# A change to a kernel

A Trainium2 kernel in raw Bass. Each change is traced through the code before it is run; then its result is given, and at the end why.

## The inputs

The reference program's inputs, by name, type and shape:

~~~text
x: float32 [1250, 768]
src: int32 [20000]
dst: int32 [20000]
edge_type_34: int32 [20000]
L0_gnn_W1: float32 [768, 768]
L0_gnn_b1: float32 [768]
L0_gnn_W2: float32 [768, 768]
L0_gnn_b2: float32 [768]
L1_gnn_W_rel: float32 [34, 768, 768]
L1_gnn_W_root: float32 [768, 768]
L1_gnn_b_rgcn: float32 [768]
L1_gnn_W_gcn: float32 [768, 768]
L1_gnn_b_gcn: float32 [768]
L2_gnn_W1: float32 [768, 768]
L2_gnn_att_src1: float32 [768]
L2_gnn_att_dst1: float32 [768]
L2_gnn_b1: float32 [768]
L2_gnn_W2: float32 [768, 768]
L2_gnn_att_src2: float32 [768]
L2_gnn_att_dst2: float32 [768]
L2_gnn_b2: float32 [768]
L3_gnn_W: float32 [768, 768]
L3_gnn_b: float32 [768]
~~~

## The kernel

This version passes the check below. Parts that the changes do not touch are left out, as marked.

~~~python
from contextlib import ExitStack
import concourse.bass as bass
from concourse import mybir
P = 128
F32 = mybir.dt.float32
F32R = mybir.dt.float32r
I32 = mybir.dt.int32
U16 = mybir.dt.uint16
BF16 = mybir.dt.bfloat16
ALU = mybir.AluOpType
ACT = mybir.ActivationFunctionType
AX = mybir.AxisListType
ds = bass.ds
FAR = 1.0e30
EPS = 1.0e-5
SLOPE = 0.2
QUAD = 4
class EdgeSems:
    def __init__(self, sem):
        self.pads = sem("pre_pads")
        self.const = sem("pre_const")
        self.zeros = sem("pre_zeros")
        self.rows = sem("pre_rows")
        self.rows2 = sem("pre_rows2")
        self.floats = sem("pre_floats")
        self.turned = sem("pre_turned")
# ... lines 27 to 36 left out
        self.recs = sem("pre_recs")
        self.rec_ready = sem("pre_rec_ready")
        self.rec_copy = sem("pre_rec_copy")
        self.chain = sem("pre_chain")
class AdjSems:
    def __init__(self, sem):
# ... lines 43 to 46 left out
        self.turned = sem("adj_turned")
        self.copied = sem("adj_copied")
        self.inv = sem("adj_inv")
        self.root = sem("adj_root")
        self.dinv = sem("adj_dinv")
# ... lines 52 to 58 stand in the diff
        self.act = sem("ln0_act")
        self.chain = sem("ln0_chain")
class RelSems:
    def __init__(self, sem):
        self.addr = sem("rel_addr")
# ... lines 64 to 69 stand in the diff
        self.mm = sem("rel_mm")
        self.ybuf = sem("rel_ybuf")
        self.yout = sem("rel_yout")
        self.stored = sem("rel_stored")
class SumSems:
    def __init__(self, sem):
        self.bias = sem("sum_bias")
        self.copied = sem("sum_copied")
        self.turned = sem("sum_turned")
# ... lines 79 to 82 left out
        self.ylow = sem("sum_ylow")
        self.ymm = sem("sum_ymm")
        self.ofree = sem("sum_ofree")
# ... lines 86 to 90 left out
        self.turned = sem(f"{name}_turned")
# ... lines 92 to 97 left out
        self.chain = sem(f"{name}_chain")
# ... lines 99 to 101 left out
        self.copied, self.turned, self.high, self.low, self.mm, self.ohigh, self.ofree = sems
        self.first, self.last = first, first + tiles
class Aggregation:
    def __init__(self, sem, name, sems, first, tiles, residual, normed, attention):
        self.high, self.low, self.mm, self.ofree = sems
        self.first, self.last = first, first + tiles
        self.bias = sem(f"{name}_bias")
# ... lines 109 to 118 left out
def gnn_stack(nc, A, out):
    x, src, dst, rel = A["x"], A["src"], A["dst"], A["edge_type_34"]
    N, D = x.shape
    E = src.shape[0]
    NR = A["L1_gnn_W_rel"].shape[0]
    KB = D // P
    KG = KB // 2
    HF = D // 2
    NT = -(-N // P)
    NP = NT * P
    EC = -(-E // P)
    ECP = -(-(EC + QUAD - 1) // QUAD) * QUAD
    EFULL = E // P
    ELAST = E - EFULL * P
    CH = NR + (E - 1) // P
    CH += CH % 2
    RC = CH + 1
    YROWS = ECP * P + P
    LASTROWS = N - (NT - 1) * P
    assert D % (2 * P) == 0 and NT % 2 == 0 and NR % 2 == 0 and KB == 6 and ELAST > 0
    x_state = nc.dram_tensor("x_state", (NP, D), F32).ap()
    h_table = nc.dram_tensor("h_table", (NP, D), F32).ap()
    records = nc.dram_tensor("records", (P * RC, 2), I32).ap()
    messages = nc.dram_tensor("messages", (YROWS, D), F32).ap()
    inv_table = nc.dram_tensor("inv_table", (NP * NR, 1), F32).ap()
    with ExitStack() as ctx:
        def sb(name, shape, dt):
            return ctx.enter_context(nc.sbuf_tensor(name, shape, dt))
        def sem(name):
            return ctx.enter_context(nc.semaphore(name))
        adj = sb("adj", [P, NT, NP], U16)
        h_act = sb("h_act", [P, NT, D], F32)
        xw = sb("xw", [P, 2, NT, D], F32R)
        w_a = sb("w_a", [P, 2, KB, D], F32R)
# ... lines 153 to 160 stand in the diff
        ident_bf = sb("ident_bf", [P, P], BF16)
        ones_r = sb("ones_r", [P, 2], F32R)
        consts = sb("consts", [P, 3], F32)
# ... lines 164 to 176 stand in the diff
        ctl_col = sb("ctl_col", [1, NT], I32)
        deg = sb("deg", [P, NT], F32)
        dinv = sb("dinv", [P, NT], F32)
        att = sb("att", [P, 2, NT], F32)
        att_two = sb("att_two", [P, 2, 1], F32)
        seg_max = sb("seg_max", [P, 2, NT], F32)
        stats = sb("stats", [P, 2, 6], F32)
        mv = sb("mv", [P, 5], F32)
        att_s, att_d = att[:, 0, :], att[:, 1, :]
        w_edge = w_index[:].bitcast(F32)
# ... lines 187 to 192 left out
        y_part = xw[:, :, 0:QUAD, :]
# ... lines 194 to 199 left out
        eq_tile = h_flat[:, 0:NT * ECP].rearrange("p (t j) -> p t j", t=NT)
        eq_work = h_flat[:, NT * ECP:2 * NT * ECP].rearrange("p (t j) -> p t j", t=NT)
        ohw = P + NP + NR
        oh = h_flat[:, n_eq:n_eq + ohw].bitcast(BF16).rearrange("p (u n) -> p u n", u=2)
        adj_t = rows_flat[:, 0:NP]
        logit = [rows_flat[:, g * (NP // 2):(g + 1) * (NP // 2)].rearrange("p (s d) -> p s d", d=P) for g in range(2)]
# ... lines 206 to 213 stand in the diff
        agg_flat = agg_w[:].rearrange("p a s d -> p (a s d)")
        zero_rows = agg_flat.bitcast(F32)[:, 0:3 * D].rearrange("p (r d) -> p r d", d=D)
        stage_a = rows_flat[:, 0:3 * P].bitcast(I32).rearrange("p (a n) -> p a n", a=3)
        stage_b = rows_flat[0:32, 3 * P:6 * P].bitcast(I32).rearrange("p (a n) -> p a n", a=3)
# ... lines 218 to 225 left out
        before = h_flat[:, work0 + 3 * ECP:work0 + 3 * ECP + P]
        ps = ctx.enter_context(nc.psum_tensor("ps", [P, 8, 512], F32))
# ... lines 228 to 233 left out
        def acc_out(u):
            return ps[:, 2 + 2 * u:4 + 2 * u, 0:HF]
        def halves(ap):
            return ap.rearrange("p (h n) -> p h n", h=2)
        LIST = ["L0a", "L0b"] + ["rel"] * NR + ["root", "L1", "L2a", "L2b", "L3"]
        w_no = {n: LIST.index(n) for n in ("L0a", "L0b", "rel", "root", "L1", "L2a", "L2b", "L3")}
        w_land = [sem(f"w_land{h}") for h in range(2)]
# ... lines 241 to 251 stand in the diff
        t_sems = [sem(f"t_{n}") for n in ("copied", "turned", "high", "low", "mm", "ohigh", "ofree")]
        g_sems = [sem(f"g_{n}") for n in ("high", "low", "mm", "ofree")]
        RESID = ("L0b", "L1", "L2b", "L3")
        T = {n: Transform(t_sems, i * NT, NT) for i, n in enumerate(STAGES)}
        G = {n: Aggregation(sem, "g" + n, g_sems, i * NT, NT, n in RESID, n != "L3", n in ("L2a", "L2b"))
             for i, n in enumerate(STAGES)}
        S = {n: ScoreSems(sem, "s" + n) for n in ("L2a", "L2b")}
# ... lines 259 to 265 stand in the diff
        DENSE = {"L0a": "L0_gnn_W1", "L0b": "L0_gnn_W2", "root": "L1_gnn_W_root", "L1": "L1_gnn_W_gcn",
                 "L2a": "L2_gnn_W1", "L2b": "L2_gnn_W2", "L3": "L3_gnn_W"}
        QMAX = NT * (ECP // QUAD)
        BH = NT // 2
        def tile_pairs(eng, body):
            with eng.Fori(0, NT // 2 - 1) as i:
                for u in range(2):
                    body(2 * i + u, u, True, True)
            body(NT - 2, 0, True, False)
            body(NT - 1, 1, False, False)
# ... lines 276 to 278 left out
        def quads(eng, t):
            q0, q1 = bounds(eng, ctl_quad, t, QMAX)
            return q0, q1, eng.value_load(ctl_col[0:1, ds(t, 1)], min_val=0, max_val=EC - 1)
        def column(c0, q, q0, k, last=ECP - 1):
            return nc.s_assert_within(c0 + q * QUAD + k - q0 * QUAD, 0, last,
                                      skip_runtime_bounds_check_because="a tile's quads end within the padded columns")
        def tile_rows(ap, t):
            return ap[:, ds(t, 1), :].rearrange("p a d -> p (a d)")
# ... lines 287 to 289 left out
        def _(sp):
            for a, v in enumerate((src, dst, rel)):
                sp.dma_start(stage_a[:, a, :], v[0:P * P].rearrange("(j i) -> j i", i=P)).then_inc(pre.rows, 16)
            sp.wait_ge(pre.pads, 1)
            for a, v in enumerate((src, dst, rel)):
                sp.dma_start(stage_b[0:EFULL - P, a, :], v[P * P:EFULL * P].rearrange("(j i) -> j i", i=P))\
                  .then_inc(pre.rows2, 16)
                sp.dma_start(stage_b[EFULL - P:EFULL - P + 1, a, 0:ELAST], v[EFULL * P:E].rearrange("(j i) -> j i", j=1))\
# ... lines 298 to 312 stand in the diff
            def dense_weights(n, w):
                for h in range(2):
                    sp.wait_ge(w_low, 2 * n - 1 + h)
# ... lines 316 to 322 stand in the diff
                    sp.wait_ge(g.xout, 16 * t)
                    if n != "L3":
                        sp.wait_ge(g.norm, t)
                    sp.dma_start(xtile, x_state[ds(t * P, P), :]).then_inc(g.xin, 16)
                    sp.wait_ge(g.xadd, t + 1)
                    if n != "L3":
                        sp.dma_start(x_state[ds(t * P, P), :], xtile).then_inc(g.xout, 16)
                    elif more:
                        sp.dma_start(out[ds(t * P, P), :], xtile).then_inc(g.xout, 16)
                    else:
                        sp.dma_start(out[t * P:N, :], xtile[0:LASTROWS, :]).then_inc(g.xout, 16)
                    if n == "L0b":
                        sp.wait_ge(g.table, 16 * t)
                        sp.wait_ge(g.act, t + 1)
                        sp.dma_start(h_table[ds(t * P, P), :], tile_rows(h_act, t)).then_inc(g.table, 16)
                tile_pairs(sp, one)
                sp.wait_ge(g.xout, 16 * NT)
                if n == "L0b":
                    sp.wait_ge(g.table, 16 * NT)
            sp.wait_ge(pre.eq_done, 1)
            for h in range(2):
                half_weights(h, A[DENSE["L0a"]])
# ... lines 345 to 357 stand in the diff
            bias_row(BIAS["L0b"], G["L0b"].bias, G["L0a"].ofree, G["L0a"].last + 2)
            w_rel = A["L1_gnn_W_rel"]
            dense_weights(w_no["rel"], w_rel[0])
            residual_tiles("L0b")
            with sp.Fori(1, NR) as r:
                for h in range(2):
                    sp.wait_ge(w_low, r * 2 + (w_no["rel"] * 2 - 1 + h))
                    sp.dma_start(w_raw[:, 3 * h:3 * h + 3, :],
# ... lines 366 to 381 stand in the diff
                half_weights(h, A[DENSE["L1"]])
            bias_row(BIAS["L1"], G["L1"].bias, Q.ofree, NT + 2)
            dense_weights(w_no["L2a"], A[DENSE["L2a"]])
            residual_tiles("L1")
            for n, last, nxt in (("L2a", "L1", "L2b"), ("L2b", "L2a", "L3")):
                sp.wait_ge(G[last].ofree, G[last].last + 2)
                if n == "L2a":
                    sp.wait_ge(G[last].norm, NT)
                for k, part in enumerate(("src", "dst")):
                    a = A[f"L2_gnn_att_{part}{1 if n == 'L2a' else 2}"]
                    sp.dma_start(att_rows[k], a.rearrange("(a d) -> a d", a=1).broadcast_to([P, D])).then_inc(S[n].att_row, 16)
# ... lines 393 to 401 left out
        def _(pool):
# ... lines 403 to 414 left out
            pool.iota(node_of[:], pattern=[[P, NT]], base=0, channel_multiplier=1,
                      allow_small_or_imprecise_dtypes=True).then_inc(pre.const, 1)
            pool.iota(col_no, pattern=[[1, ECP]], base=0, channel_multiplier=0,
                      allow_small_or_imprecise_dtypes=True).then_inc(pre.const, 1)
            pool.iota(col_up, pattern=[[1, ECP]], base=1, channel_multiplier=0,
                      allow_small_or_imprecise_dtypes=True).then_inc(pre.const, 1)
            pool.iota(col_down, pattern=[[-1, ECP]], base=ECP, channel_multiplier=0,
                      allow_small_or_imprecise_dtypes=True).then_inc(pre.const, 1)
            pool.memset(w_index[:], 0).then_inc(pre.const, 1)
            pool.wait_ge(pre.const, 13)
            pool.affine_select(out=ident[:], in_=ident[:], compare_op=ALU.not_equal, fill=1.0, base=0,
                               pattern=[[-1, P]], channel_multiplier=1).then_inc(pre.const, 1)
# ... lines 427 to 433 stand in the diff
            pool.wait_ge(pre.recs, 16)
# ... lines 435 to 445 stand in the diff
                for k in range(4):
                    put(4 * i + k, k, i)
            for j in range((EC - 1) // 4 * 4, EC):
# ... lines 449 to 493 stand in the diff
            def split_high(n, slot, after, count):
                act.wait_ge(after, count)
                for h in range(2):
                    act.wait_ge(w_land[h], n * 16 + 16)
                    act.activation(w_slot[slot][:, 0, 3 * h:3 * h + 3, :], w_raw[:, 3 * h:3 * h + 3, :], ACT.Copy)\
                       .then_inc(w_high, 1)
            def turn_high(s, t, busy):
                for g in range(KG):
                    act.wait_ge(s.turned, KG * t + (g + 1))
                    if busy:
                        act.wait_ge(s.mm, KG * t + (g + 1 - KG))
                    act.activation(h_t[:, 0, 2 * g:2 * g + 2, :], turn_group(g).rearrange("p (k n) -> p k n", k=2), ACT.Copy)\
                       .then_inc(s.high, 1)
            def transform(n):
                s = T[n]
                turn_high(s, s.first, False)
                def one(t, u, more, _):
# ... lines 511 to 513 left out
                    act.activation(halves(tile_rows(xw[:, 0], t)), acc_out(u), ACT.Copy,
                                   scale=dinv[:, ds(t, 1)] if n not in S else 1.0).then_inc(s.ohigh, 1)
# ... lines 516 to 537 left out
            def agg_gat(n):
                g, s = G[n], S[n]
                act.wait_ge(T[n].ofree, T[n].last + 2)
                for k in range(2 * NT):
                    if k >= 2:
                        act.wait_ge(s.best, k - 1)
                    act.activation(pen[:, k % 2, :], adj[:, k // 2, (k % 2) * (NP // 2):(k % 2 + 1) * (NP // 2)], ACT.Relu,
                                   bias=consts[:, 1:2], scale=-FAR).then_inc(s.pen, 1)
                def weights(t, busy):
                    act.wait_ge(s.row, t + 1)
                    for k in range(2):
                        if busy:
                            act.wait_ge(g.low, 2 * t + (2 * g.first + k - 1))
                        for b in range(BH):
                            ins = act.activation(logit[k][:, b, :], score_row(t, 0), ACT.Identity,
                                                 bias=att_s[:, BH * k + b:BH * k + b + 1])
# ... lines 554 to 589 left out
            act.sem_inc(R.yout, 2)
            act.wait_ge(G["L0b"].mm, 2 * G["L0b"].last)
            turn_high(R, 0, False)
            with act.Fori(0, NR // 2) as i:
                for u in range(2):
                    r = 2 * i + u
                    c0, c1 = bounds(act, ctl_rel, r, CH)
                    split_high(r + (w_no["rel"] + 1), 1 - u, R.mm, c0 * KG)
                    with act.Fori(c0, c1) as c:
# ... lines 599 to 605 stand in the diff
                    act.wait_ge(Q.turned, KG * t + (g + 1))
                    act.wait_ge(Q.mm, KG * t)
                    act.activation(h_t[:, 0, 2 * g:2 * g + 2, :], turn_group(g).rearrange("p (k n) -> p k n", k=2), ACT.Copy)\
                       .then_inc(Q.high, 1)
# ... lines 610 to 619 stand in the diff
            split_high(w_no["L2a"], 0, T["L1"].mm, KG * T["L1"].last)
            agg_gcn("L1")
            transform("L2a")
            split_high(w_no["L2b"], 0, T["L2a"].mm, KG * T["L2a"].last)
# ... lines 624 to 630 left out
        def _(dve):
# ... lines 632 to 647 left out
            def transform(n):
# ... lines 649 to 653 left out
                if n in S:
                    dve.wait_ge(S[n].att_row, 32)
                def one(t, u, more, _):
                    if more:
                        dve.wait_ge(s.turned, KG * t + KG * s.first)
                        copy(t + 1, 1 - u)
                        turn_low(s, t + (s.first + 1))
                    dve.wait_ge(s.ohigh, t + (s.first + 1))
                    ins = dve.scalar_tensor_tensor(
                        halves(tile_rows(xw[:, 1], t)), acc_out(u), 1.0 if n in S else dinv[:, ds(t, 1)],
# ... lines 664 to 670 stand in the diff
                    ins.then_inc(s.ofree, 1)
                    if n in S:
                        dve.wait_ge(s.ofree, t + (s.first + 3))
                        dve.tensor_copy(att[:, :, ds(t, 1)], att_two[:]).then_inc(S[n].kept, 1)
# ... lines 675 to 685 stand in the diff
                dve.wait_ge(s.chain, wait_chain + 2)
                dve.wait_ge(s.stat, t + 1)
                dve.tensor_scalar(tile_rows(h_act, t), xtile, mv[:, 0:1], mv[:, 3:4], ALU.subtract, ALU.mult)\
                   .then_inc(s.norm, 1)
            def finish(n, t, u):
                g = G[n]
                dve.wait_ge(g.mm, 2 * t + 2 * (g.first + 1))
                scale = dinv[:, ds(t, 1)]
                if n in S:
# ... lines 695 to 701 stand in the diff
                    dve.wait_ge(g.ofree, t + (g.first + 3))
                    dve.sem_inc(g.norm, 1)
                    return
                dve.wait_ge(g.ofree, t + (g.first + 3))
                dve.wait_ge(g.xin, t * 16 + 16)
# ... lines 707 to 713 stand in the diff
                    for k in range(2):
                        dve.wait_ge(g.high, 2 * t + (2 * g.first + k + 1))
                        b = slice(BH * k, BH * (k + 1))
# ... lines 717 to 719 left out
                if n == STAGES[0]:
                    dve.sem_inc(g.ofree, 2)
                dve.wait_ge(g.bias, 16)
# ... lines 723 to 865 left out
            with dve.Fori(0, NT) as t:
# ... lines 867 to 869 left out
                q0, q1, c0 = quads(dve, t)
                with dve.Fori(q0, q1) as q:
                    for k in range(QUAD):
                        j = column(c0, q, q0, k)
                        o = oh[:, k % 2]
                        dve.wait_ge(C.mm, q * QUAD + (k + 1))
                        dve.tensor_scalar(o[:, 0:P], iota_n[:, ds(t * P, P)], edge[:, 1, ds(j, 1)], None, ALU.is_equal)
                        dve.tensor_scalar(o[:, P:P + NP], iota_n[:], edge[:, 0, ds(j, 1)], None, ALU.is_equal)
                        dve.tensor_scalar(o[:, P + NP:ohw], iota_n[:, 0:NR], edge[:, 2, ds(j, 1)], None, ALU.is_equal)\
                           .then_inc(C.hot, 1)
                dve.wait_ge(C.evac, t + 1)
# ... lines 881 to 894 stand in the diff
            split_low(w_no["L0b"], 0)
            agg_gcn("L0a")
            dve.wait_ge(G["L0a"].act, NT)
# ... lines 898 to 904 stand in the diff
                    c0, c1 = bounds(dve, ctl_rel, r, CH)
# ... lines 906 to 911 stand in the diff
            dve.sem_inc(Q.ylow, QUAD)
            with dve.Fori(0, NT) as t:
                dve.wait_ge(Q.turned, KG * t)
                dve.tensor_copy(rows[:, 0, :], tile_rows(h_act, t)).then_inc(Q.copied, 1)
                turn_low(Q, t)
                q0, q1, c0 = quads(dve, t)
                with dve.Fori(q0, q1) as q:
                    for k in range(QUAD):
                        j = column(c0, q, q0, k)
# ... lines 921 to 930 stand in the diff
            transform("L1")
            split_low(w_no["L2a"], 0)
            agg_gcn("L1")
            dve.wait_ge(G["L1"].act, NT)
# ... lines 935 to 937 left out
            dve.wait_ge(G["L2a"].act, NT)
# ... lines 939 to 941 left out
            dve.wait_ge(G["L2b"].act, NT)
# ... lines 943 to 945 left out
        def _(pe):
            def turn(s, tile):
                for g in range(KG):
                    for k in (2 * g, 2 * g + 1):
                        ins = pe.transpose(turn_out(k), tile[:, k * P:(k + 1) * P], ident[:])
                    ins.then_inc(s.turned, 1)
            def products(s, t, g, w, acc, stop):
                pe.wait_ge(s.low, KG * t + (g + 1))
                for k in (2 * g, 2 * g + 1):
                    for a, b in ((0, 0), (0, 1), (1, 0)):
                        for h in range(2):
                            ins = pe.matmul(acc(h), h_t[:, a, k, :], w[:, b, k, h * HF:(h + 1) * HF],
# ... lines 958 to 975 left out
            def aggregate(n):
                g = G[n]
                gat = n in S
                def rows_of_scores(t):
                    pe.wait_ge(S[n].diag, t + 1)
                    for which in range(2):
                        ins = pe.matmul(score_row(t, which), ones[:], diag[:, which * P:(which + 1) * P], start=True, stop=True)
                    ins.then_inc(S[n].row, 1)
                if gat:
                    s = S[n]
                    pe.wait_ge(s.best, 2 * NT)
                    for t in range(NT):
                        ins = pe.transpose(ps_flat[:, t * P:(t + 1) * P], low_best[:, t * P:(t + 1) * P], ident[:])
                    ins.then_inc(s.turned, 1)
                    rows_of_scores(0)
                def one(t, u, more, _):
                    if gat and more:
                        rows_of_scores(t + 1)
                    for k in range(2):
# ... lines 995 to 997 left out
                        for b in range(BH * k, BH * (k + 1)):
                            for a, c in ((0, 0), (0, 1), (1, 0)):
                                first, last = b == 0 and a == 0 and c == 0, b == NT - 1 and a == 1
                                for h in range(2):
                                    ins = pe.matmul(ps[:, 2 + 2 * u + h, 0:HF], agg_w[:, a, b, :],
                                                    xw[:, c, b, h * HF:(h + 1) * HF], start=first, stop=last,
                                                    skip_group_check=True)
                                if gat and c == 0:
                                    ins = pe.matmul(ps[:, 2 + 2 * u, HF:HF + 2], agg_w[:, a, b, :], ones_r[:],
# ... lines 1007 to 1011 left out
            for a in range(3):
                pe.transpose(ps[:, 0, a * P:(a + 1) * P], float_a[:, a, :], ident[:])
                ins = pe.transpose(ps[:, 1, a * 32:(a + 1) * 32], float_b[:, a, :], ident[0:32, 0:32])
# ... lines 1015 to 1023 left out
            pe.matmul(ps[:, 4, 64:64 + NR], ones[:], own, start=True, stop=True, skip_group_check=True).then_inc(pre.prefix, 1)
            cuts = [(0, 512), (512, 1024), (1024, NP + NR)]
            pe.wait_ge(pre.rec_ready, 1)
            pe.sem_inc(C.mm, 2)
            with pe.Fori(0, NT) as t:
                pe.wait_ge(C.self_hot, t + 1)
                pe.wait_ge(C.evac, t)
# ... lines 1031 to 1037 stand in the diff
                        pe.wait_ge(C.hot, q * QUAD + (k + 1))
                        for lo, hi in cuts:
                            ins = pe.matmul(ps_flat[:, lo:hi], oh[:, k % 2, 0:P], oh[:, k % 2, P + lo:P + hi],
                                            start=False, stop=True, skip_group_check=True)
                        ins.then_inc(C.mm, 1)
                pe.wait_ge(C.evac, t + 1)
                pe.wait_ge(C.copied, t)
                for b in range(NT):
                    ins = pe.transpose(ps_flat[:, 3 * 512 + b * P:3 * 512 + (b + 1) * P], adj_t[:, b * P:(b + 1) * P], ident[:])
                ins.then_inc(C.turned, 1)
            pe.wait_ge(C.copied, NT)
            transform("L0a")
            aggregate("L0a")
            transform("L0b")
# ... lines 1052 to 1069 stand in the diff
                        products(R, c, 2, w_slot[u], rel_acc(c), True)
            chunks = pe.value_load(ctl_rel[0:1, NR:NR + 1], min_val=1, max_val=CH)
            pe.wait_ge(R.low, chunks * KG + KG)
            pe.wait_ge(R.yout, chunks + 2)
            pe.wait_ge(w_low, 2 * (w_no["root"] + 1))
            pe.sem_inc(Q.ymm, QUAD)
            with pe.Fori(0, NT) as t:
                pe.wait_ge(Q.copied, t + 1)
                pe.wait_ge(Q.low, KG * t)
                turn(Q, rows[:, 0, :])
# ... lines 1080 to 1086 stand in the diff
                        pe.wait_ge(Q.ylow, q * QUAD + (k + 1 + QUAD))
                        for b in range(2):
                            for h in range(2):
                                ins = pe.matmul(rel_acc(t)(h), agg_w[:, 0, k, :], y_part[:, b, k, h * HF:(h + 1) * HF],
                                                start=False, stop=True, skip_group_check=True)
                        ins.then_inc(Q.ymm, 1)
# ... lines 1093 to 1115 left out
~~~

## The check

Each version is built for the chip and then run in the instruction-level simulator with its race detector on. The run must end, and the outputs must be finite and agree with the reference within bounds. A version can fail by a data race, a semaphore race, a deadlock, NaN or inf, wrong values, a read of memory that it has not written, or a refusal by the build. The simulator fills memory that was never written with NaN and refuses most reads of bytes that still belong to an earlier tile.

## Change 1, to the kernel above

~~~diff
--- before.py
+++ after.py
@@ -52,7 +52,6 @@
         self.chain = sem("adj_chain")
 class NormSems:
     def __init__(self, sem):
-        self.land = sem("ln0_land")
         self.stat = sem("ln0_stat")
         self.root = sem("ln0_root")
         self.norm = sem("ln0_norm")
@@ -64,6 +63,7 @@
         self.got = sem("rel_got")
         self.wgot = sem("rel_wgot")
         self.wkept = sem("rel_wkept")
+        self.copied = sem("rel_copied")
         self.turned = sem("rel_turned")
         self.high = sem("rel_high")
         self.low = sem("rel_low")
@@ -153,8 +153,8 @@
         w_raw = sb("w_raw", [P, KB, D], F32)
         agg_w = sb("agg_w", [P, 2, NT, P], F32R)
         h_t = sb("h_t", [P, 2, KB, P], F32R)
-        rows = sb("rows", [P, 3, D], F32)
-        bias = sb("bias", [P, D], F32)
+        rows = sb("rows", [P, 4, D], F32)
+        bias = rows[:, 3, :]
         iota_n = sb("iota_n", [P, NP], U16)
         ident = sb("ident", [P, P], F32)
         ones = sb("ones", [P, P], F32)
@@ -164,13 +164,12 @@
         node_of = sb("node_of", [P, NT], F32)
         edge = sb("edge", [P, 3, ECP], F32)
         rec_out = sb("rec_out", [P, ECP, 3], I32)
-        rec_in = sb("rec_in", [P, RC, 2], I32)
+        rec_in = sb("rec_in", [P, RC + 2, 2], I32)
         rec_stage = sb("rec_stage", [P, 4, 3], I32)
-        gather_at = sb("gather_at", [P, 1], I32)
-        scatter_at = sb("scatter_at", [P, 2], I32)
-        w_index = sb("w_index", [P, RC + 1], I32)
-        w_at = sb("w_at", [P, 1], I32)
-        w_got = sb("w_got", [P, 1], F32)
+        at_flat = rec_stage[:].rearrange("p a w -> p (a w)")
+        gather_at, w_at, scatter_at = at_flat[:, 0:1], at_flat[:, 1:2], at_flat[:, 2:4]
+        w_got = at_flat[:, 4:5].bitcast(F32)
+        w_index = sb("w_index", [P, RC + 2], I32)
         ctl_rel = sb("ctl_rel", [1, NR + 2], I32)
         ctl_half = sb("ctl_half", [1, 2], I32)
         ctl_quad = sb("ctl_quad", [1, NT + 1], I32)
@@ -206,8 +205,7 @@
         low_best = rows_flat[:, 0:NP]
         pen = rows_flat[:, NP:NP + NP // 2].bitcast(BF16).rearrange("p (u n) -> p u n", u=2)
         xtile = rows[:, 2, :]
-        att_rows = [xtile, bias[:]]
-        y_raw = [w_raw[:, 2 * b:2 * b + 2, :] for b in range(2)]
+        att_rows = [xtile, bias]
         agg_f = agg_w[:].bitcast(F32)
         self_hot = rows_flat[:, NP:NP + (NP + NR) // 2].bitcast(BF16)
         diag = rows_flat[:, NP:NP + 2 * P]
@@ -241,11 +239,12 @@
         w_high = sem("w_high")
         w_low = sem("w_low")
         pre = EdgeSems(sem)
-        x_copy, x_zero, y_zero = sem("x_copy"), sem("x_zero"), sem("y_zero")
+        x_land = [sem(f"x_land{u}") for u in range(2)]
+        x_copy, zeroed = sem("x_copy"), sem("zeroed")
         rec_slot = [sem(f"rec_slot{k}") for k in range(4)]
         rec_back = sem("rec_back")
         inv_store = sem("inv_store")
-        pool_turn, dve_turn, pe_turn = sem("pool_turn"), sem("dve_turn"), sem("pe_turn")
+        turn_taken = sem("turn_taken")
         C = AdjSems(sem)
         LN = NormSems(sem)
         STAGES = ("L0a", "L0b", "L1", "L2a", "L2b", "L3")
@@ -259,7 +258,7 @@
         R = RelSems(sem)
         y_store = [sem(f"y_store{u}") for u in range(2)]
         Q = SumSems(sem)
-        y_land = [sem(f"y_land{b}") for b in range(2)]
+        y_land = [sem(f"y_land{b}") for b in range(QUAD)]
         block = ctx.enter_context(nc.Block())
         BIAS = {"L0a": "L0_gnn_b1", "L0b": "L0_gnn_b2", "L1": "L1_gnn_b_gcn", "L2a": "L2_gnn_b1", "L2b": "L2_gnn_b2",
                 "L3": "L3_gnn_b"}
@@ -298,15 +297,15 @@
                   .then_inc(pre.rows2, 16)
             sp.dma_start(x_state[0:N, :], x).then_inc(x_copy, 16)
             sp.wait_ge(pre.zeros, 1)
-            sp.dma_start(x_state[N:NP, :], zero_rows[0:NP - N, 0, :]).then_inc(x_zero, 16)
+            sp.dma_start(x_state[N:NP, :], zero_rows[0:NP - N, 0, :]).then_inc(zeroed, 16)
             at = E
             while at < ECP * P:
                 n = min(ECP * P - at, 3 * 80)
                 sp.dma_start(messages[at:at + n, :].rearrange("(p r) d -> p r d", r=3), zero_rows[0:n // 3, :, :])\
-                  .then_inc(y_zero, 16)
+                  .then_inc(zeroed, 16)
                 at += n
             sp.wait_ge(pre.filled, 1)
-            sp.dma_start(records.rearrange("(p c) w -> p c w", p=P), rec_in[:]).then_inc(pre.recs, 16)
+            sp.dma_start(records.rearrange("(p c) w -> p c w", p=P), rec_in[:, 0:RC, :]).then_inc(pre.recs, 16)
             def half_weights(h, w):
                 sp.dma_start(w_raw[:, 3 * h:3 * h + 3, :], w[3 * h * P:3 * (h + 1) * P, :].rearrange("(k p) d -> p k d", p=P))\
                   .then_inc(w_land[h], 16)
@@ -316,7 +315,7 @@
                     half_weights(h, w)
             def bias_row(name, signal, after, count):
                 sp.wait_ge(after, count)
-                sp.dma_start(bias[:], A[name].rearrange("(a d) -> a d", a=1).broadcast_to([P, D])).then_inc(signal, 16)
+                sp.dma_start(bias, A[name].rearrange("(a d) -> a d", a=1).broadcast_to([P, D])).then_inc(signal, 16)
             def residual_tiles(n):
                 g = G[n]
                 def one(t, u, more, _):
@@ -345,13 +344,14 @@
             sp.wait_ge(C.inv, NT)
             sp.dma_start(inv_table.rearrange("(t p r) a -> p t (r a)", p=P, r=NR), inv_cnt).then_inc(inv_store, 16)
             sp.wait_ge(x_copy, 16)
-            sp.wait_ge(x_zero, 16)
-            sp.wait_ge(y_zero, 16 * 2)
+            sp.wait_ge(zeroed, 16 * 3)
             sp.wait_ge(C.turned, NT)
-            def first_norm(t, u, more, _):
-                sp.wait_ge(LN.norm, t)
-                sp.dma_start(xtile, x_state[ds(t * P, P), :]).then_inc(LN.land, 16)
-            tile_pairs(sp, first_norm)
+            for u in range(2):
+                sp.dma_start(rows[:, 1 + u, :], x_state[u * P:(u + 1) * P, :]).then_inc(x_land[u], 16)
+            with sp.Fori(1, NT // 2) as i:
+                for u in range(2):
+                    sp.wait_ge(LN.norm, 2 * i + (u - 1))
+                    sp.dma_start(rows[:, 1 + u, :], x_state[ds(i * (2 * P) + u * P, P), :]).then_inc(x_land[u], 16)
             sp.wait_ge(inv_store, 16)
             bias_row(BIAS["L0a"], G["L0a"].bias, C.dinv, 1)
             dense_weights(w_no["L0b"], A[DENSE["L0b"]])
@@ -366,16 +366,15 @@
                                  w_rel[ds(r, 1), 3 * h * P:3 * (h + 1) * P, :].rearrange("a (k p) d -> p (a k) d", p=P))\
                       .then_inc(w_land[h], 16)
             dense_weights(w_no["root"], A[DENSE["root"]])
-            bias_row("L1_gnn_b_rgcn", Q.bias, G["L0b"].ofree, G["L0b"].last + 2)
             sp.wait_ge(w_low, 2 * (w_no["root"] + 1))
-            sp.wait_ge(R.stored, 1)
+            bias_row("L1_gnn_b_rgcn", Q.bias, R.stored, 1)
             with sp.Fori(0, NT) as t:
                 q0, q1, c0 = quads(sp, t)
                 with sp.Fori(q0, q1) as q:
-                    for b in range(2):
-                        j = column(c0, q, q0, 2 * b, ECP - 2)
-                        sp.wait_ge(Q.ylow, q * QUAD + 2 * b + 2)
-                        sp.dma_start(y_raw[b], messages[ds(j * P, 2 * P), :].rearrange("(a p) d -> p a d", p=P))\
+                    for b in range(QUAD):
+                        j = column(c0, q, q0, b)
+                        sp.wait_ge(Q.ylow, q * QUAD + b + 1)
+                        sp.dma_start(w_raw[:, b, :], messages[ds(j * P, P), :])\
                           .then_inc(y_land[b], 16)
             sp.wait_ge(Q.ofree, NT + 2)
             for h in range(2):
@@ -427,7 +426,7 @@
             pool.affine_select(out=before[:], in_=before[:], compare_op=ALU.is_gt, fill=0.0, base=0,
                                pattern=[[1, P]], channel_multiplier=-1).then_inc(pre.const, 1)
             pool.memset(rec_in[:, :, 0:1], 0).then_inc(pre.const, 1)
-            pool.iota(rec_in[:, :, 1:2], pattern=[[0, RC], [1, 1]], base=ECP * P, channel_multiplier=1).then_inc(pre.const, 1)
+            pool.iota(rec_in[:, :, 1:2], pattern=[[0, RC + 2], [1, 1]], base=ECP * P, channel_multiplier=1).then_inc(pre.const, 1)
             pool.iota(rec_out[:, :, 2:3], pattern=[[P, ECP], [1, 1]], base=0, channel_multiplier=1).then_inc(pre.const, 1)
             pool.wait_ge(pre.const, 18)
             pool.sem_inc(pre.filled, 1)
@@ -435,11 +434,11 @@
             pool.wait_ge(pre.rec_ready, 1)
             def put(j, k, turn):
                 pool.wait_ge(rec_slot[k], 16 * turn)
-                pool.sem_inc(pool_turn, 1)
+                pool.sem_inc(turn_taken, 1)
                 pool.tensor_copy(rec_stage[:, k, :], rec_out[:, ds(j, 1), :].rearrange("p a w -> p (a w)"))\
                     .then_inc(pre.rec_copy, 1)
                 pool.wait_ge(pre.rec_copy, j + 1)
-                pool.sem_inc(pool_turn, 1)
+                pool.sem_inc(turn_taken, 1)
                 pool.indirect_dma_start(out=records, out_offset=bass.IndirectOffsetOnAxis(rec_stage[:, k, 0:1], 0),
                                         in_=rec_stage[:, k, 1:3], in_offset=None).then_inc(rec_slot[k], 16)
             with pool.Fori(0, (EC - 1) // 4) as i:
@@ -449,45 +448,49 @@
                 put(j, j % 4, j // 4)
             for k in range(4):
                 pool.wait_ge(rec_slot[k], 16 * len(range(k, EC, 4)))
-            pool.dma_start(rec_in[:], records.rearrange("(p c) w -> p c w", p=P)).then_inc(rec_back, 16)
+            pool.dma_start(rec_in[:, 0:RC, :], records.rearrange("(p c) w -> p c w", p=P)).then_inc(rec_back, 16)
             pool.wait_ge(inv_store, 16)
             pool.wait_ge(rec_back, 16)
             pool.wait_ge(G["L0b"].table, 16 * NT)
             def gather(c, copied):
-                pool.tensor_copy(gather_at[:], rec_in[:, ds(c, 1), 0:1].rearrange("p a w -> p (a w)")).then_inc(R.addr, 1)
-                pool.tensor_copy(w_at[:], w_index[:, ds(c, 1)]).then_inc(R.addr, 1)
+                pool.tensor_copy(gather_at, rec_in[:, ds(c, 1), 0:1].rearrange("p a w -> p (a w)")).then_inc(R.addr, 1)
+                pool.tensor_copy(w_at, w_index[:, ds(c, 1)]).then_inc(R.addr, 1)
                 pool.wait_ge(R.addr, copied)
-                pool.sem_inc(pool_turn, 1)
-                pool.indirect_dma_start(out=rows[:, 0, :], out_offset=None, in_=h_table,
-                                        in_offset=bass.IndirectOffsetOnAxis(gather_at[:], 0)).then_inc(R.got, 16)
-                pool.indirect_dma_start(out=w_got[:], out_offset=None, in_=inv_table,
-                                        in_offset=bass.IndirectOffsetOnAxis(w_at[:], 0)).then_inc(R.wgot, 16)
+                pool.sem_inc(turn_taken, 1)
+                pool.indirect_dma_start(out=rows[:, 1, :], out_offset=None, in_=h_table,
+                                        in_offset=bass.IndirectOffsetOnAxis(gather_at, 0)).then_inc(R.got, 16)
+                pool.indirect_dma_start(out=w_got, out_offset=None, in_=inv_table,
+                                        in_offset=bass.IndirectOffsetOnAxis(w_at, 0)).then_inc(R.wgot, 16)
+            def keep(c):
+                pool.wait_ge(R.wgot, c * 16 + 16)
+                pool.sem_inc(turn_taken, 1)
+                pool.tensor_copy(w_edge[:, ds(c, 1)], w_got).then_inc(R.wkept, 1)
+                pool.wait_ge(R.wkept, c + 1)
+                pool.sem_inc(turn_taken, 1)
+                pool.wait_ge(R.copied, c + 1)
+                pool.sem_inc(turn_taken, 1)
             gather(0, 2)
+            keep(0)
+            gather(1, 4)
             pairs = pool.value_load(ctl_half[0:1, 0:1], min_val=1, max_val=CH // 2)
             with pool.Fori(0, pairs) as i:
                 for u in range(2):
                     c = 2 * i + u
-                    pool.wait_ge(R.wgot, c * 16 + 16)
-                    pool.sem_inc(pool_turn, 1)
-                    pool.tensor_copy(w_edge[:, ds(c, 1)], w_got[:]).then_inc(R.wkept, 1)
-                    pool.wait_ge(R.wkept, c + 1)
-                    pool.sem_inc(pool_turn, 1)
-                    pool.wait_ge(R.turned, KG * c + KG)
-                    pool.sem_inc(pool_turn, 1)
-                    gather(c + 1, 3 * c + 4)
+                    keep(c + 1)
+                    gather(c + 2, 3 * c + 6)
                     pool.wait_ge(y_store[u], 16 * i)
                     pool.sem_inc(R.ybuf, 1)
                     pool.tensor_copy(scatter_at[:, u:u + 1], rec_in[:, ds(c, 1), 1:2].rearrange("p a w -> p (a w)"))\
                         .then_inc(R.addr, 1)
-                    pool.wait_ge(R.addr, 3 * c + 5)
-                    pool.sem_inc(pool_turn, 1)
+                    pool.wait_ge(R.addr, 3 * c + 7)
+                    pool.sem_inc(turn_taken, 1)
                     pool.wait_ge(R.yout, c + 3)
-                    pool.sem_inc(pool_turn, 1)
+                    pool.sem_inc(turn_taken, 1)
                     pool.indirect_dma_start(out=messages, out_offset=bass.IndirectOffsetOnAxis(scatter_at[:, u:u + 1], 0),
-                                            in_=rows[:, 1 + u, :], in_offset=None).then_inc(y_store[u], 16)
-            for s, n in ((y_store[0], 0), (y_store[1], 0), (R.got, 16), (R.wgot, 16)):
-                pool.wait_ge(s, pairs * (32 if n else 16) + n)
-                pool.sem_inc(pool_turn, 1)
+                                            in_=rows[:, 2 + u, :], in_offset=None).then_inc(y_store[u], 16)
+            for s, n, more in ((y_store[0], 16, 0), (y_store[1], 16, 0), (R.got, 32, 32), (R.wgot, 32, 32)):
+                pool.wait_ge(s, pairs * n + more)
+                pool.sem_inc(turn_taken, 1)
             pool.sem_inc(R.stored, 1)
         @block.scalar
         def _(act):
@@ -599,7 +602,7 @@
                         turn_high(R, c + 1, True)
                         act.wait_ge(R.mm, c * KG + KG)
                         act.wait_ge(R.ybuf, c + 1)
-                        act.activation(rows[:, ds(c % 2 + 1, 1), :].rearrange("p a (h n) -> p (a h) n", h=2),
+                        act.activation(rows[:, ds(c % 2 + 2, 1), :].rearrange("p a (h n) -> p (a h) n", h=2),
                                        ps[:, ds(c % 2 * 2 + 2, 2), 0:HF], ACT.Copy).then_inc(R.yout, 1)
             with act.Fori(0, NT) as t:
                 for g in range(KG):
@@ -610,10 +613,10 @@
                 q0, q1, c0 = quads(act, t)
                 with act.Fori(q0, q1) as q:
                     for k in range(QUAD):
-                        act.wait_ge(y_land[k // 2], q * 16 + 16)
+                        act.wait_ge(y_land[k], q * 16 + 16)
                         act.wait_ge(Q.ymm, q * QUAD + (k + 1))
                         j = column(c0, q, q0, k)
-                        act.activation(y_part[:, 0, k, :], y_raw[k // 2][:, k % 2, :], ACT.Copy,
+                        act.activation(y_part[:, 0, k, :], w_raw[:, k, :], ACT.Copy,
                                        scale=w_edge[:, ds(j, 1)]).then_inc(Q.yhigh, 1)
             split_high(w_no["L1"], 0, Q.mm, KG * NT)
             transform("L1")
@@ -664,7 +667,7 @@
                         halves(tile_rows(xw[:, 0], t).bitcast(F32)), ALU.mult, ALU.subtract)
                     if n in S:
                         dve.wait_ge(S[n].kept, t)
-                        dve.sem_inc(dve_turn, 1)
+                        dve.sem_inc(turn_taken, 1)
                         for k in range(2):
                             ins = dve.tensor_tensor_reduce(halves(agg_flat[:, k * D:(k + 1) * D]), acc_out(u), halves(att_rows[k]),
                                                            1.0, 0.0, ALU.mult, ALU.add, att_two[:, k, :])
@@ -675,11 +678,11 @@
                 if n == STAGES[0]:
                     dve.sem_inc(s.ofree, 2)
                 tile_pairs(dve, one)
-            def normalize(s, t, chain, wait_chain):
+            def normalize(s, t, xtile, wait_chain):
                 dve.bn_stats(stats[:, 0, :], xtile[:, 0:HF])
                 dve.bn_stats(stats[:, 1, :], xtile[:, HF:D]).then_inc(s.chain, 1)
                 dve.wait_ge(s.chain, wait_chain + 1)
-                dve.sem_inc(dve_turn, 1)
+                dve.sem_inc(turn_taken, 1)
                 dve.bn_aggr(mv[:, 0:2], stats[:].rearrange("p a b -> p (a b)")).then_inc(s.stat, 1)
                 dve.wait_ge(s.root, t + 1)
                 dve.reciprocal(mv[:, 3:4], mv[:, 2:3]).then_inc(s.chain, 1)
@@ -695,7 +698,7 @@
                     dve.reciprocal(mv[:, 4:5], ps[:, 2 + 2 * u, HF:HF + 1]).then_inc(g.chain, 1)
                     dve.wait_ge(g.chain, (3 * t if n in RESID else t) + 1)
                     scale = mv[:, 4:5]
-                ins = dve.scalar_tensor_tensor(halves(tile_rows(h_act, t)), acc_out(u), scale, halves(bias[:]),
+                ins = dve.scalar_tensor_tensor(halves(tile_rows(h_act, t)), acc_out(u), scale, halves(bias),
                                                ALU.mult, ALU.add)
                 ins.then_inc(g.ofree, 1)
                 if n not in RESID:
@@ -707,7 +710,7 @@
                 dve.tensor_tensor(xtile, xtile, tile_rows(h_act, t), ALU.add).then_inc(g.xadd, 1)
                 if n != "L3":
                     dve.wait_ge(g.xadd, t + 1)
-                    normalize(g, t, None, 3 * t + 1 if n in S else 2 * t)
+                    normalize(g, t, xtile, 3 * t + 1 if n in S else 2 * t)
             def agg_gcn(n):
                 g = G[n]
                 def low(t):
@@ -881,14 +884,14 @@
                 inv = tile_rows(inv_cnt, t)
                 dve.tensor_scalar(inv, ps_flat[:, NP:NP + NR], 1.0, None, ALU.max).then_inc(C.chain, 1)
                 dve.wait_ge(C.chain, t + 1)
-                dve.sem_inc(dve_turn, 1)
+                dve.sem_inc(turn_taken, 1)
                 dve.reciprocal(inv, inv).then_inc(C.inv, 1)
             dve.wait_ge(C.root, 1)
             dve.reciprocal(dinv[:], small[:, 7, 0:NT]).then_inc(C.dinv, 1)
             split_low(w_no["L0a"], 0)
             def first_norm(t, u, more, _):
-                dve.wait_ge(LN.land, t * 16 + 16)
-                normalize(LN, t, None, 2 * t)
+                dve.wait_ge(x_land[u], t * 8 + 16 - 8 * u)
+                normalize(LN, t, rows[:, 1 + u, :], 2 * t)
             tile_pairs(dve, first_norm)
             dve.wait_ge(LN.act, NT)
             transform("L0a")
@@ -898,7 +901,14 @@
             transform("L0b")
             split_low(w_no["rel"], 0)
             agg_gcn("L0b")
+            def copy_rows(c):
+                dve.wait_ge(R.turned, KG * c)
+                dve.wait_ge(R.got, 16 * c + 16)
+                dve.tensor_copy(rows[:, 0, :], rows[:, 1, :]).then_inc(R.copied, 1)
+            dve.wait_ge(R.got, 16)
+            dve.tensor_copy(rows[:, 0, :], rows[:, 1, :]).then_inc(R.copied, 1)
             turn_low(R, 0)
+            copy_rows(1)
             with dve.Fori(0, NR // 2) as i:
                 for u in range(2):
                     r = 2 * i + u
@@ -906,6 +916,7 @@
                     split_low(r + (w_no["rel"] + 1), 1 - u)
                     with dve.Fori(c0, c1) as c:
                         turn_low(R, c + 1)
+                        copy_rows(c + 2)
             dve.wait_ge(Q.bias, 16)
             dve.wait_ge(G["L0b"].act, NT)
             dve.sem_inc(Q.ofree, 2)
@@ -921,10 +932,10 @@
                         dve.wait_ge(Q.ymm, q * QUAD + (k + 1))
                         dve.tensor_scalar(agg_w[:, 0, k, :], iota_n[:, ds(t * P, P)], edge[:, 1, ds(j, 1)], None, ALU.is_equal)
                         dve.wait_ge(Q.yhigh, q * QUAD + (k + 1))
-                        dve.scalar_tensor_tensor(y_part[:, 1, k, :], y_raw[k // 2][:, k % 2, :], w_edge[:, ds(j, 1)],
+                        dve.scalar_tensor_tensor(y_part[:, 1, k, :], w_raw[:, k, :], w_edge[:, ds(j, 1)],
                                                  y_part[:, 0, k, :].bitcast(F32), ALU.mult, ALU.subtract).then_inc(Q.ylow, 1)
                 dve.wait_ge(Q.ymm, q1 * QUAD + QUAD)
-                dve.tensor_tensor(halves(tile_rows(h_act, t)), ps[:, ds(t % 2 * 2 + 2, 2), 0:HF], halves(bias[:]), ALU.add)\
+                dve.tensor_tensor(halves(tile_rows(h_act, t)), ps[:, ds(t % 2 * 2 + 2, 2), 0:HF], halves(bias), ALU.add)\
                    .then_inc(Q.ofree, 1)
             dve.wait_ge(Q.ofree, NT + 2)
             split_low(w_no["L1"], 0)
@@ -1031,7 +1042,7 @@
                 pe.wait_ge(C.inv, t)
                 for lo, hi in cuts:
                     pe.matmul(ps_flat[:, lo:hi], ident_bf[:], self_hot[:, lo:hi], start=True, stop=False, skip_group_check=True)
-                pe.sem_inc(pe_turn, 1)
+                pe.sem_inc(turn_taken, 1)
                 q0, q1 = bounds(pe, ctl_quad, t, QMAX)
                 with pe.Fori(q0, q1) as q:
                     for k in range(QUAD):
@@ -1052,18 +1063,18 @@
             aggregate("L0b")
             def rel_acc(c):
                 return lambda h: ps[:, ds(c % 2 * 2 + (2 + h), 1), 0:HF]
-            pe.wait_ge(R.got, 16)
+            pe.wait_ge(R.copied, 1)
             turn(R, rows[:, 0, :])
             with pe.Fori(0, NR // 2) as i:
                 for u in range(2):
                     r = 2 * i + u
                     pe.wait_ge(w_low, r * 2 + 2 * (w_no["rel"] + 1))
-                    pe.sem_inc(pe_turn, 1)
+                    pe.sem_inc(turn_taken, 1)
                     c0, c1 = bounds(pe, ctl_rel, r, CH)
                     with pe.Fori(c0, c1) as c:
                         pe.wait_ge(R.yout, c + 1)
                         products(R, c, 0, w_slot[u], rel_acc(c), True)
-                        pe.wait_ge(R.got, c * 16 + 32)
+                        pe.wait_ge(R.copied, c + 2)
                         pe.wait_ge(R.low, c * KG + KG)
                         turn(R, rows[:, 0, :])
                         products(R, c, 1, w_slot[u], rel_acc(c), True)
@@ -1080,7 +1091,7 @@
                 pe.wait_ge(Q.ofree, t + 1)
                 for g in range(KG):
                     products(Q, t, g, w_a, rel_acc(t), False)
-                pe.sem_inc(pe_turn, 1)
+                pe.sem_inc(turn_taken, 1)
                 q0, q1 = bounds(pe, ctl_quad, t, QMAX)
                 with pe.Fori(q0, q1) as q:
                     for k in range(QUAD):
~~~

### Trace

1. Hunks in order.
 - Semaphores: `ln0_land` leaves and `rel_copied` enters. `x_land` becomes a pair, `y_land` four, `x_zero` and `y_zero` become `zeroed`, and the three turn semaphores become `turn_taken`.
 - Buffers: `rows` has four slots and `bias` is slot 3. `gather_at`, `w_at`, `scatter_at` and `w_got` become words of `rec_stage`. `rec_in` and `w_index` end at RC + 2 columns.
 - First norm: two x tiles, in slots 1 and 2.
 - Relation phase: gather into slot 1, DVE copies to slot 0, ACT evacuates to slots 2 and 3, and pool runs one gather further ahead.
 - Sum phase: `Q.bias` loads after `R.stored`, and messages land one column per `w_raw` slot.

2. Space and counts. `rows` grows by 3072 bytes per partition and the old `bias` gives 3072 back; the rest is a few words. Listed semaphores change by +1 net. The whole count cannot be formed from the printed lines.

3. Does a shared semaphore let a wrong increment meet a wait? `turn_taken` has no printed wait. `zeroed` gets one x DMA and the two message DMAs that the old `16 * 2` counted; `16 * 3` needs every one. Closed.

4. First norm. DVE waits `x_land[u]` for `t * 8 + 16 - 8 * u`: t=0 gives 16, t=1 16, t=2 32, and t=NT-1 gives 8·NT, the full count of that slot's NT/2 loads. SP reloads tile 2i+u after `LN.norm` reaches 2i+u-1, which is tile 2i+u-2 finished, the slot's last reader. One load per semaphore is in flight. Slots 1 and 2 earlier held `adj_t` and `self_hot`; PE reads both before the last `C.turned`, which SP waits for.

5. The old single tile also kept `mv` safe: tile t+1 landed only after norm t. Now tile 1 lands early. Can `bn_aggr` of tile 1 overwrite `mv` while norm 0 reads it? Between them stand two `bn_stats` and `dve.wait_ge(s.chain, wait_chain + 1)`. The second `bn_stats` increments that chain after norm 0 on the same queue; the Trainium skill calls VectorE's queue strict FIFO. The passing code also covers the first `bn_stats` by the second's increment. ACT's read of the variance is covered by `s.root`. Closed.

6. `bias` in slot 3: do any views reach it? `pen` ends at NP + NP/2, `diag` at NP + 256. With KB == 6, D is 768, so slot 3 starts at word 2304. The third matmul cut `(1024, NP + NR)` stays within one 512-column bank, so NP < 1536 and, NT being even, NP is at most 1280. `pen` then ends at 1920. No printed view reaches it.

7. ACT writes slot 2 for chunk 0, and slot 2 is `xtile`. Is the last L0b `xout` store finished? Pool waits only `table`. ACT, however, runs `split_high` for the next weight first and needs its `w_land`; SP issues that load after `residual_tiles` waited `g.xout, 16 * NT`. Slot 3's last bias read by DVE precedes `R.copied` on DVE, and PE's products follow that. Closed.

8. Aliased words. Every scatter through `rec_stage` is awaited by the `rec_slot` waits before the first `gather`. Gather, weight index, two scatter words and `w_got` use distinct columns 0, 1, 2–3, 4. `w_got` is a same-width bitcast.

9. Pool counters. `R.addr`: 2, then 4; chunk 0 reaches 6 then 7; chunk 1 reaches 9 then 10, equal to 3c+6 and 3c+7. Before `gather(c + 2)` reuses its words, `keep(c + 1)` waits `wgot` 16(c+2) and `copied` c+2; the latter follows `got` 16(c+2). So both DMAs have finished and slot 1 is drained. Over 2·pairs chunks the gathers number 2·pairs+2, matching `pairs * 32 + 32`.

10. Indices. The last gather is c+2 = CH+1 = RC at most: `rec_in` column RC is filled by the memset and iota, and `w_index` column RC by its whole-buffer memset. The row index there is 0, valid in `h_table` and `inv_table`. The extra keep writes column CH at most.

11. Does the longer pipeline cycle? DVE copies chunk 0; PE turns it; `copy_rows(1)` needs `turned` 3 and `got` 32; pool issues gather 1 after `copied` 1. In the middle, DVE's copy c+2 needs gather c+2, which needs pool to pass `R.yout` for chunk c-1. PE finishes that chunk with `copied` c+1, supplied two trips before. At the end DVE needs `turned` KG·(chunks+1), PE's initial turn plus one per chunk; pool needs only `copied` chunks+1. Old waits on `yout` already need chunks equal to 2·pairs, else pool would stop. `split_high` waits on earlier chunks only. No cycle.

12. Slot 0 handover: the last `copy_rows` has no reader and no wait on its final `R.copied`; the first `Q.copied` copy rewrites slot 0. Is that a race? Both are writes by VectorE, whose FIFO and drain order keep the later write last; between them DVE waits `Q.bias`. PE reads only after the second. The skill's same-engine warning concerns a read of fresh data, which this is not. A detector demanding a semaphore here is a residual risk.

13. `Q.bias` writes slot 3 after `R.stored`, so after all scatters and their ACT writes. `R.stored` depends on nothing behind DVE's `Q.bias` wait. No cycle.

14. Message loads: initial `Q.ylow` is 4. Slot b of quad q waits 4q+b+1: quad 1 slot 0 needs 5, exactly quad 0 column 0 consumed by DVE, which itself waited `yhigh`. Each `y_land[k]` counts 16 per quad with one load in flight. `w_raw` slots 0–3 are free after root's `w_low`; L1 weights wait `Q.ofree` NT+2. Column bounds use ECP-1 and 128 rows, inside `messages`.

15. Forecast: a pass. The riskiest access is the gather into slot 1, closed by `pool.wait_ge(R.copied, c + 1)` inside `keep`; the slot 0 rewrite of step 12 is the leading doubt, as a possible data race.

Verdict before the run: it passes the check (chance of passing: 75 in 100).

### Result

The version failed with a data race.

~~~text
RaceCondition: Single-core race (core 0)
WRITE(rows) without proper synchronization with prior op WRITE(rows) which is DVE instruction #1674, but this WRITE is only synchronized with DVE instructions through #1670.
Prior Instruction I-3691 : DVE TensorCopy wait:S[rel_got]>=R[DVE_tmp_3688] out=[dt.float32@rows_set:[[3072, 128], [1, 768]]] in=[dt.float32@rows_set+768:[[3072, 128], [1, 768]]]  update:S[rel_copied]++1
Current Instruction I-3708 : DVE TensorCopy out=[dt.float32@rows_set:[[3072, 128], [1, 768]]] in=[dt.float32@h_act_set:R[DVE_tmp_3713][[7680, 128], [1, 768]]]  update:S[sum_copied]++1
  Fil
~~~

## Why change 1 failed

Another version passed the same check. Against the failing version:

~~~diff
--- before.py
+++ after.py
@@ -917,6 +917,8 @@
                     with dve.Fori(c0, c1) as c:
                         turn_low(R, c + 1)
                         copy_rows(c + 2)
+            chunks = dve.value_load(ctl_rel[0:1, NR:NR + 1], min_val=1, max_val=CH)
+            dve.wait_ge(R.copied, chunks + 2)
             dve.wait_ge(Q.bias, 16)
             dve.wait_ge(G["L0b"].act, NT)
             dve.sem_inc(Q.ofree, 2)
~~~

Message: two DVE writes to slot 0 of `rows`. The prior one is the TensorCopy that waits `rel_got` and increments `rel_copied`, from `copy_rows`: `dve.tensor_copy(rows[:, 0, :], rows[:, 1, :]).then_inc(R.copied, 1)`. The later one is the sum phase's `dve.tensor_copy(rows[:, 0, :], tile_rows(h_act, t)).then_inc(Q.copied, 1)`.

Copies are numbered 0 and 1 before the loop, then `copy_rows(c + 2)` per chunk, so `chunks + 2` in all. PE waits `R.copied` only to `c + 2`, at most `chunks + 1`, and pool's `keep` to the same count. The last copy has no waiter. At t=0, `dve.wait_ge(Q.turned, KG * t)` is a wait for 0, and the other waits printed between carry no evidence of that copy. Hence ordering is proved only through DVE #1670, short of #1674.

The repair's `dve.wait_ge(R.copied, chunks + 2)` requires every increment, so it supplies the missing completion order. That is a cure under the checker's rule that two VectorE writes to the same bytes need a covering wait or an explicit drain between them, a rule that the message shows for this pair.

For a chip it is unclear (not run): the Trainium skill calls VectorE's queue strict FIFO with a flush between ops, but warns that the flush is no visibility fence; its measured cases are read-after-write, not two writes.

The trace in hindsight. Step 12 found the exact pair and closed it wrongly: "Both are writes by VectorE, whose FIFO and drain order keep the later write last". It assumed queue order counts as completion order, and took the skill's same-engine warning, which is indeed about a read after a write, as leave for a write after a write.

The printed code argued otherwise: DVE waits on its own earlier increments recur, for instance `dve.wait_ge(S[n].kept, t)` before `att_two`, which an earlier DVE copy reads, is rewritten, and `dve.wait_ge(C.chain, t + 1)` before the in-place reciprocal. Counting `chunks + 2` increments against waits that stop at `chunks + 1` shows the gap. Step 15 kept it only as a doubt.

Step 5 leaned on the same queue order in citing the strict FIFO; its chain increment by the later `bn_stats` was not the pair reported. Step 13's claim that nothing cycles was not contradicted. Before the change slot 0 was filled by pool's gather, and PE's `pe.wait_ge(R.got, c * 16 + 32)` reached the last of those gathers, `chunks + 1` in all, so every fill of slot 0 had a waiter; `Q.bias` did not yet follow `R.stored`.

To carry over. When a change moves a buffer's fill onto VectorE, count its increments against the highest wait; a final prefetch without a waiter still needs a wait that covers it, or an explicit drain, before that engine rewrites the buffer under this checker.
